# A change to a kernel

A Trainium2 kernel in Tile for eight cores. Each change is traced through the code before it is run; then its result is given, and at the end why.

## The inputs

From the reference program:

~~~python
kernel_name = 'mk_adj_preln_d1_adj_r2_ff9b28'
_drawn_inputs = setup_float32
def setup_float32(seed: int=0):
    np.random.seed(seed)
    _w = jnp.asarray
    def _rec_inputs():
        import jax
        import jax.numpy as jnp
        _gk = jax.random.key(0)
        x = -0.0005963 + 1.001 * jax.random.normal(jax.random.fold_in(_gk, 1), (2048, 256), jnp.float32)
        _w = (1.0 + jnp.arange(2048, dtype=jnp.float32)) ** (-0.5)
        _w = _w / _w.mean()
        _pij = jnp.clip(0.0078125 * _w[:, None] * _w[None, :], 0.0, 1.0)
        _a = jax.random.uniform(jax.random.fold_in(_gk, 2), (2048, 2048)) < _pij
        _af = _a.astype(jnp.float32)
        adj = _af
        return (x, adj)
    x, adj = _rec_inputs()
    def _L0_gnn_setup():
        import jax, jax.numpy as jnp
        import numpy as np
        N = 3072
        D_IN = 256
        D_OUT = 256
        DENSITY = 0.005
        key = jax.random.key(0)
        ks = jax.random.split(key, 12)
        x = jax.random.normal(ks[0], (N, D_IN), dtype=jnp.float32)
        adj_a = (jax.random.uniform(ks[1], (N, N)) < DENSITY).astype(jnp.float32)
        adj_b = (jax.random.uniform(ks[2], (N, N)) < DENSITY).astype(jnp.float32)
        W_sa = jax.random.normal(ks[3], (D_IN, D_OUT), dtype=jnp.float32) * (1.414 / np.sqrt(D_IN + D_OUT))
        a_sa = jax.random.normal(ks[4], (1, 2 * D_OUT), dtype=jnp.float32) * (1.414 / np.sqrt(1 + 2 * D_OUT))
        stdv = 1.0 / np.sqrt(D_OUT)
        W_gcnb = jax.random.uniform(ks[5], (D_IN, D_OUT), minval=-stdv, maxval=stdv, dtype=jnp.float32)
        b_gcnb = jax.random.uniform(ks[6], (D_OUT,), minval=-stdv, maxval=stdv, dtype=jnp.float32)
        s = 1.0 / np.sqrt(2 * D_IN)
        Wa = jax.random.uniform(ks[7], (1, 2 * D_IN), minval=-s, maxval=s, dtype=jnp.float32)
        ba = jax.random.uniform(ks[8], (1,), minval=-s, maxval=s, dtype=jnp.float32)
        Wb = jax.random.uniform(ks[9], (1, 2 * D_IN), minval=-s, maxval=s, dtype=jnp.float32)
        bb = jax.random.uniform(ks[10], (1,), minval=-s, maxval=s, dtype=jnp.float32)
        return {'x': x, 'adj_a': adj_a, 'adj_b': adj_b, 'W_sa': W_sa, 'a_sa': a_sa, 'W_gcnb': W_gcnb, 'b_gcnb': b_gcnb, 'Wa': Wa, 'ba': ba, 'Wb': Wb, 'bb': bb}
    _L0_gnn_all = _L0_gnn_setup()
    _L0_gnn_in = {k: v for k, v in _L0_gnn_all.items() if k in ('W_sa', 'a_sa', 'W_gcnb', 'b_gcnb', 'Wa', 'ba', 'Wb', 'bb')}
    del _L0_gnn_all
    return {'x': x, 'adj': adj, 'L0_gnn_W_sa': _L0_gnn_in['W_sa'], 'L0_gnn_a_sa': _L0_gnn_in['a_sa'], 'L0_gnn_W_gcnb': _L0_gnn_in['W_gcnb'], 'L0_gnn_b_gcnb': _L0_gnn_in['b_gcnb'], 'L0_gnn_Wa': _L0_gnn_in['Wa'], 'L0_gnn_ba': _L0_gnn_in['ba'], 'L0_gnn_Wb': _L0_gnn_in['Wb'], 'L0_gnn_bb': _L0_gnn_in['bb']}
def setup_float32(seed=0):
    import zlib
    import numpy as np
    out = dict(_drawn_inputs(seed))
    spreads = {}
    factors = {'L0_gnn_W_sa': 2.942, 'L0_gnn_a_sa': 8.0, 'L0_gnn_b_gcnb': 23.426, 'L0_gnn_Wa': 4.262}
    for name, (base, spread) in spreads.items():
        noise = np.random.default_rng([zlib.crc32(name.encode()), seed]).standard_normal(out[name].shape)
        drawn = base * np.exp(spread * noise) if base else spread * noise
        out[name] = jnp.asarray(drawn.astype(out[name].dtype))
    for name, factor in factors.items():
        out[name] = (out[name] * factor).astype(out[name].dtype)
    return out
def setup_inputs():
    return {k: jnp.asarray(v).astype(jnp.bfloat16) for k, v in setup_float32(0).items()}
~~~

## The kernel

This version passes the check below.

~~~python
from concourse import mybir
from concourse.masks import make_identity
F32 = mybir.dt.float32
BF = mybir.dt.bfloat16
F16 = mybir.dt.float16
OP = mybir.AluOpType
ACT = mybir.ActivationFunctionType
C8 = ("core_a", "core_b", "hbm")
def input_shard_spec():
    return {"x": (C8, None), "adj": (C8, None)}
def kernel(tc, ins, outs):
    nc = tc.nc
    x, adj, out = ins["x"], ins["adj"], outs[0]
    W_sa, a_sa, W_g, b_g = ins["L0_gnn_W_sa"], ins["L0_gnn_a_sa"], ins["L0_gnn_W_gcnb"], ins["L0_gnn_b_gcnb"]
    Wa, ba, Wb, bb = ins["L0_gnn_Wa"], ins["L0_gnn_ba"], ins["L0_gnn_Wb"], ins["L0_gnn_bb"]
    D = 256
    with tc.sbuf_pool(name="sb", bufs=1) as p, tc.psum_pool(name="pt", bufs=2) as ptp, \
            tc.psum_pool(name="acc", bufs=1) as accp, tc.psum_pool(name="misc", bufs=2) as mp:
        xs = p.tile([128, 2, D], BF, name="xs")
        nc.sync.dma_start(out=xs[:], in_=x[:, :].rearrange("(t p) d -> p t d", p=128))
        rows = p.tile([1, 512 * 3 + 256 + 2], BF, name="rows")
        nc.scalar.dma_start(out=rows[:, 0:512], in_=a_sa[:, :])
        wsa = p.tile([128, 2, D], BF, name="wsa")
        nc.scalar.dma_start(out=wsa[:], in_=W_sa[:, :].rearrange("(k p) d -> p k d", p=128))
        ad = p.tile([128, 2, 2048], BF, name="ad")
        av = adj[:, :].rearrange("(t p) j -> p t j", p=128)
        for k in range(4):
            nc.sync.dma_start(out=ad[:, :, k * 512:(k + 1) * 512], in_=av[:, :, k * 512:(k + 1) * 512])
        nc.scalar.dma_start(out=rows[:, 512:1024], in_=Wa[:, :])
        nc.scalar.dma_start(out=rows[:, 1024:1536], in_=Wb[:, :])
        nc.gpsimd.dma_start(out=rows[:, 1536:1792], in_=b_g[:].unsqueeze(0))
        nc.gpsimd.dma_start(out=rows[:, 1792:1793], in_=ba[:].unsqueeze(0))
        nc.gpsimd.dma_start(out=rows[:, 1793:1794], in_=bb[:].unsqueeze(0))
        wg = p.tile([128, 2, 258], BF, name="wg")
        nc.scalar.dma_start(out=wg[:, :, 0:256], in_=W_g[:, :].rearrange("(k p) d -> p k d", p=128))
        ident = p.tile([128, 128], BF, name="ident")
        make_identity(nc, ident[:])
        ones = p.tile([128, 128], BF, name="ones")
        nc.vector.memset(ones[:], 1.0)
        inv32 = p.tile([128, 1], BF, name="inv32")
        nc.vector.memset(inv32[:], 1.0 / 32)
        wsaT = p.tile([128, 2, D], BF, name="wsaT")
        pw = mp.tile([128, 2, D], BF, name="pw", tag="misc")
        for k in range(2):
            for ko in range(2):
                nc.tensor.transpose(pw[:, ko, k * 128:(k + 1) * 128], wsa[:, k, ko * 128:(ko + 1) * 128], ident[:])
        nc.vector.tensor_copy(wsaT[:], pw[:])
        parep = mp.tile([128, 2, 129], F32, name="parep", tag="misc")
        for ko in range(2):
            nc.tensor.matmul(parep[:, ko, 0:128], rows[0:1, ko * 128:(ko + 1) * 128], ones[0:1, 0:128], start=True, stop=True)
            nc.tensor.matmul(parep[:, ko, 128:129], rows[0:1, 256 + ko * 128:256 + (ko + 1) * 128], ones[0:1, 0:1], start=True, stop=True)
        arep = p.tile([128, 2, 129], BF, name="arep")
        nc.vector.tensor_copy(arep[:], parep[:])
        pwl = mp.tile([128, 2, 129], F32, name="pwl", tag="misc")
        for k in range(2):
            for ko in range(2):
                nc.tensor.matmul(pwl[:, k, :], wsaT[:, ko, k * 128:(k + 1) * 128], arep[:, ko, :], start=(ko == 0), stop=(ko == 1))
        wl = p.tile([128, 2, 128], BF, name="wl")
        wcol = p.tile([128, 2, 4], BF, name="wcol")
        nc.vector.tensor_copy(wl[:], pwl[:, :, 0:128])
        nc.vector.tensor_copy(wcol[:, :, 0:1], pwl[:, :, 128:129])
        nc.vector.tensor_copy(wcol[:, :, 1:2], pwl[:, :, 0:1])
        pg = mp.tile([128, 8], F32, name="pg", tag="misc")
        for n, base in enumerate((512, 1024)):
            for q in range(4):
                nc.tensor.matmul(pg[:, n * 4 + q:n * 4 + q + 1], rows[0:1, base + q * 128:base + (q + 1) * 128], ones[0:1, 0:1], start=True, stop=True)
        pgv = pg[:].rearrange("p (n h k) -> p h k n", n=2, h=2)
        nc.vector.tensor_copy(wg[:, :, 256:258], pgv[:, 0])
        nc.vector.tensor_copy(wcol[:, :, 2:4], pgv[:, 1])
        st = p.tile([128, 2, 6], F32, name="st")
        mv = p.tile([128, 2, 2], F32, name="mv")
        rstd = p.tile([128, 2], F32, name="rstd")
        hn = p.tile([128, 2, D], BF, name="hn")
        mine32 = p.tile([128, 260], F32, name="mine32")
        mine = mine32[:].bitcast(BF)
        for t in range(2):
            nc.vector.bn_stats(st[:, t, :], xs[:, t, :])
            nc.vector.bn_aggr(mv[:, t, :], st[:, t, :])
        ve = p.tile([128, 2], F32, name="ve")
        mh = p.tile([128, 2], F32, name="mh")
        nc.vector.memset(mh[:], -0.5)
        nc.vector.tensor_scalar_add(ve[:], mv[:, :, 1], 1e-5)
        nc.gpsimd.tensor_tensor(rstd[:], ve[:], mh[:], op=OP.pow)
        for t in range(2):
            nc.vector.tensor_scalar(hn[:, t, :], xs[:, t, :], mv[:, t, 0:1], rstd[:, t:t + 1], op0=OP.subtract, op1=OP.mult)
        h = mine[:, 0:512].rearrange("p (t d) -> p t d", t=2)
        nc.vector.tensor_scalar_max(mine[:, 0:512], hn[:].rearrange("p t d -> p (t d)"), 0.0)
        hT = p.tile([128, 2, 256], BF, name="hT")
        ph = mp.tile([128, 2, 256], BF, name="ph", tag="misc")
        for t in range(2):
            for k in range(2):
                nc.tensor.transpose(ph[:, k, t * 128:(t + 1) * 128], h[:, t, k * 128:(k + 1) * 128], ident[:])
        nc.vector.tensor_copy(hT[:], ph[:])
        prow = mp.tile([128, 2, 4], F32, name="prow", tag="misc")
        for t in range(2):
            for k in range(2):
                nc.tensor.matmul(prow[:, t, :], hT[:, k, t * 128:(t + 1) * 128], wcol[:, k, :], start=(k == 0), stop=(k == 1))
        mf = mine32[:, 256:260]
        nc.vector.tensor_scalar_mul(mf[:, 0:2], prow[:, :, 0], 100.0 / 99.0)
        nc.vector.tensor_scalar_mul(mf[:, 2:4], prow[:, :, 0], 1.0 / 99.0)
        rsc = p.tile([128, 2, 4], F32, name="rsc")
        nc.vector.tensor_copy(rsc[:], prow[:])
        every32 = p.tile([128, 8, 260], F32, name="every32")
        every = every32[:].bitcast(BF)
        with tc.collective(replica_groups=[list(range(8))], shared_outs=[every32[:]], sems=1) as cc:
            (recv,) = cc.sems
            inc = cc.remote_dma_broadcast_einops(every32[:], mine32[:], remote_sem=recv, repeat="R p f -> S p R f")
            cc.wait_inc(recv, inc, acquire=[every32[:]])
        psl = accp.tile([128, 256], F32, name="psl")
        for k in range(2):
            nc.tensor.matmul(psl[:], wl[:, k, :], hT[:, k, :], start=(k == 0), stop=(k == 1))
        adT = p.tile([128, 16, 256], BF, name="adT")
        for k in range(4):
            pt = ptp.tile([128, 4, 256], BF, name="pt", tag="pt")
            for q in range(4):
                for ih in range(2):
                    c = (k * 4 + q) * 128
                    nc.tensor.transpose(pt[:, q, ih * 128:(ih + 1) * 128], ad[:, ih, c:c + 128], ident[:])
            if k % 2:
                nc.scalar.copy(adT[:, k * 4:(k + 1) * 4, :], pt[:])
            else:
                nc.vector.tensor_copy(adT[:, k * 4:(k + 1) * 4, :], pt[:])
        AH = accp.tile([128, 2, 256], F32, name="AH")
        EH = accp.tile([128, 2, 256], F32, name="EH")
        RS = accp.tile([128, 256], F32, name="RS")
        def hs(jt, k):
            return every[:, jt // 2, (jt % 2) * 256 + k * 128:(jt % 2) * 256 + (k + 1) * 128]
        for k in range(2):
            for jt in range(16):
                nc.tensor.matmul(AH[:, k, :], hs(jt, k), adT[:, jt, :], start=(jt == 0), stop=(jt == 15))
        SL = p.tile([128, 256], F16, name="SL")
        nc.vector.tensor_copy(SL[:], psl[:])
        M = p.tile([128, 16, 256], F16, name="M")
        X = p.tile([128, 16, 256], BF, name="X")
        Q = p.tile([128, 16, 256], BF, name="Q")
        ET = p.tile([128, 16, 256], BF, name="ET")
        for g in range(4):
            nc.vector.tensor_scalar(Q[:, 4 * g:4 * g + 4, :], adT[:, 4 * g:4 * g + 4, :], 0.0, None, op0=OP.not_equal)
        for jt in range(16):
            ef = every32[:, jt // 2, 256:260]
            t = jt % 2
            nc.vector.tensor_scalar(M[:, jt, :], SL[:], ef[:, t:t + 1], ef[:, 2 + t:3 + t], op0=OP.add, op1=OP.max)
            if jt % 4 == 3:
                g = slice(jt - 3, jt + 1)
                nc.scalar.activation(X[:, g, :], M[:, g, :], ACT.Exp, scale=-0.99)
                nc.vector.tensor_tensor(ET[:, g, :], X[:, g, :], Q[:, g, :], op=OP.mult)
        for jt in range(16):
            for k in range(2):
                nc.tensor.matmul(EH[:, k, :], hs(jt, k), ET[:, jt, :], start=(jt == 0 and k == 0), stop=(jt == 15 and k == 1))
            nc.tensor.matmul(RS[:], ones[:], ET[:, jt, :], start=(jt == 0), stop=(jt == 15))
        AHs = p.tile([128, 2, 256], BF, name="AHs")
        EHs = p.tile([128, 2, 256], BF, name="EHs")
        RSs = p.tile([128, 256], F32, name="RSs")
        nc.scalar.copy(AHs[:], AH[:])
        nc.vector.tensor_copy(EHs[:], EH[:])
        nc.scalar.copy(RSs[0:1, :], RS[0:1, :])
        one1 = p.tile([1, 1], F32, name="one1")
        nc.vector.memset(one1[:], 1.0)
        y = p.tile([128, 2, D], BF, name="y")
        eps = p.tile([128, 2], F32, name="eps")
        lneps = p.tile([128, 1], F32, name="lneps")
        nc.vector.memset(lneps[:], -11.512925464970229)
        nc.scalar.activation(eps[:], rsc[:, :, 1], ACT.Exp, scale=0.01, bias=lneps[:])
        xh = p.tile([128, 2, D], F32, name="xh")
        nc.vector.tensor_scalar_add(xh[:], xs[:], 0.5)
        for ih in range(2):
            i0, i1 = ih * 128, (ih + 1) * 128
            pb = ptp.tile([128, 258], F32, name="pb", tag="pt")
            nc.tensor.matmul(pb[:], ones[0:1, 0:128], rows[:, 1536:1794], start=True, stop=False)
            for k in range(2):
                nc.tensor.matmul(pb[:], AHs[:, k, i0:i1], wg[:, k, :], start=False, stop=(k == 1))
            pa = mp.tile([128, 257], F32, name="pa", tag="misc")
            for k in range(2):
                nc.tensor.matmul(pa[:, 0:256], EHs[:, k, i0:i1], wsa[:, k, :], start=(k == 0), stop=(k == 1))
            nc.tensor.matmul(pa[:, 256:257], RSs[0:1, i0:i1], one1[:], start=True, stop=True)
            sc = p.tile([128, 8], F32, name="sc%d" % ih)
            nc.vector.tensor_tensor(sc[:, 0:2], pb[:, 256:258], rsc[:, ih, 2:4], op=OP.add)
            nc.scalar.activation(sc[:, 2:4], sc[:, 0:2], ACT.Tanh, scale=0.5)
            nc.vector.tensor_scalar(sc[:, 4:6], sc[:, 2:4], 0.5, 0.5, op0=OP.mult, op1=OP.add)
            nc.vector.tensor_tensor(sc[:, 6:7], pa[:, 256:257], eps[:, ih:ih + 1], op=OP.add)
            nc.vector.reciprocal(sc[:, 6:7], sc[:, 6:7])
            nc.vector.tensor_tensor(sc[:, 7:8], sc[:, 4:5], sc[:, 6:7], op=OP.mult)
            z1 = p.tile([128, D], F32, name="z1%d" % ih)
            nc.scalar.activation(z1[:], pb[:, 0:256], ACT.Copy, scale=sc[:, 5:6])
            z = p.tile([128, D], F32, name="z%d" % ih)
            nc.vector.scalar_tensor_tensor(z[:], pa[:, 0:256], sc[:, 7:8], z1[:], op0=OP.mult, op1=OP.add)
            th = p.tile([128, D], F32, name="th%d" % ih)
            nc.scalar.activation(th[:], z[:], ACT.Tanh, scale=0.5)
            nc.vector.scalar_tensor_tensor(y[:, ih, :], th[:], 0.5, xh[:, ih, :], op0=OP.mult, op1=OP.add)
        oall = p.tile([128, 8, 512], BF, name="oall")
        with tc.collective(replica_groups=[list(range(8))], shared_outs=[oall[:]], sems=1) as cc:
            (recv,) = cc.sems
            inc = cc.remote_dma_broadcast_einops(oall[:], y[:].rearrange("p t d -> p (t d)"), remote_sem=recv, repeat="R p f -> S p R f")
            cc.wait_inc(recv, inc, acquire=[oall[:]])
        ov = out[:, :].rearrange("(r t p) d -> p r t d", r=8, t=2)
        oa = oall[:].rearrange("p r (t d) -> p r t d", t=2)
        nc.sync.dma_start(out=ov[:, 0:4], in_=oa[:, 0:4])
        nc.scalar.dma_start(out=ov[:, 4:8], in_=oa[:, 4:8])
~~~

## The check

Each version is built for the chip and then run in the instruction-level simulator with its race detector on. The run must end, and the outputs must be finite and agree with the reference within bounds. A version can fail by a data race, a semaphore race, a deadlock, NaN or inf, wrong values, a read of memory that it has not written, or a refusal by the build. The simulator fills memory that was never written with NaN and refuses most reads of bytes that still belong to an earlier tile. Tile gives a tile its slot at its first write; tiles of one tag take their slots in the order in which the code first writes them, while other ready work may be reordered; a deadlock over slots is found when the kernel is built.

## Change 1, to the kernel above

~~~diff
--- before.py
+++ after.py
@@ -1,5 +1,6 @@
 from concourse import mybir
 from concourse.masks import make_identity
+from concourse.libnrt import logical_to_physical_core_id, PhysicalAddress, get_dma_mask_from_physical
 F32 = mybir.dt.float32
 BF = mybir.dt.bfloat16
 F16 = mybir.dt.float16
@@ -17,182 +18,244 @@
     with tc.sbuf_pool(name="sb", bufs=1) as p, tc.psum_pool(name="pt", bufs=2) as ptp, \
             tc.psum_pool(name="acc", bufs=1) as accp, tc.psum_pool(name="misc", bufs=2) as mp:
         xs = p.tile([128, 2, D], BF, name="xs")
+        rows = p.tile([1, 512 * 3 + 256 + 2], BF, name="rows")
+        wsa = p.tile([128, 2, D], BF, name="wsa")
+        ad = [p.tile([128, 2, 512], BF, name="ad%d" % k) for k in range(4)]
+        wg = p.tile([128, 2, 258], BF, name="wg")
+        av = adj[:, :].rearrange("(t p) j -> p t j", p=128)
         nc.sync.dma_start(out=xs[:], in_=x[:, :].rearrange("(t p) d -> p t d", p=128))
-        rows = p.tile([1, 512 * 3 + 256 + 2], BF, name="rows")
         nc.scalar.dma_start(out=rows[:, 0:512], in_=a_sa[:, :])
-        wsa = p.tile([128, 2, D], BF, name="wsa")
         nc.scalar.dma_start(out=wsa[:], in_=W_sa[:, :].rearrange("(k p) d -> p k d", p=128))
-        ad = p.tile([128, 2, 2048], BF, name="ad")
-        av = adj[:, :].rearrange("(t p) j -> p t j", p=128)
         for k in range(4):
-            nc.sync.dma_start(out=ad[:, :, k * 512:(k + 1) * 512], in_=av[:, :, k * 512:(k + 1) * 512])
-        nc.scalar.dma_start(out=rows[:, 512:1024], in_=Wa[:, :])
-        nc.scalar.dma_start(out=rows[:, 1024:1536], in_=Wb[:, :])
-        nc.gpsimd.dma_start(out=rows[:, 1536:1792], in_=b_g[:].unsqueeze(0))
-        nc.gpsimd.dma_start(out=rows[:, 1792:1793], in_=ba[:].unsqueeze(0))
-        nc.gpsimd.dma_start(out=rows[:, 1793:1794], in_=bb[:].unsqueeze(0))
-        wg = p.tile([128, 2, 258], BF, name="wg")
-        nc.scalar.dma_start(out=wg[:, :, 0:256], in_=W_g[:, :].rearrange("(k p) d -> p k d", p=128))
+            nc.sync.dma_start(out=ad[k][:], in_=av[:, :, k * 512:(k + 1) * 512])
+        nc.sync.dma_start(out=rows[:, 512:1024], in_=Wa[:, :])
+        nc.sync.dma_start(out=rows[:, 1024:1536], in_=Wb[:, :])
+        nc.sync.dma_start(out=rows[:, 1536:1792], in_=b_g[:].unsqueeze(0))
+        nc.sync.dma_start(out=rows[:, 1792:1793], in_=ba[:].unsqueeze(0))
+        nc.sync.dma_start(out=rows[:, 1793:1794], in_=bb[:].unsqueeze(0))
+        epst = p.tile([128, 1], F32, name="epst")
+        nc.vector.memset(epst[:], 1e-5)
+        sq = p.tile([128, 4], F32, name="sq")
+        nc.scalar.activation(sq[:, 2:3], epst[:], ACT.Sqrt)
+        ones = p.tile([128, 256], BF, name="ones")
+        nc.vector.memset(ones[:], 1.0)
         ident = p.tile([128, 128], BF, name="ident")
         make_identity(nc, ident[:])
-        ones = p.tile([128, 128], BF, name="ones")
-        nc.vector.memset(ones[:], 1.0)
         inv32 = p.tile([128, 1], BF, name="inv32")
         nc.vector.memset(inv32[:], 1.0 / 32)
+        lneps = p.tile([128, 1], F32, name="lneps")
+        nc.vector.memset(lneps[:], -11.512925464970229)
+        AH = accp.tile([128, 2, 256], F32, name="AH")
+        EH = [accp.tile([128, 2, 128], F32, name="EH%d" % i) for i in range(2)]
+        RS = accp.tile([128, 256], F32, name="RS")
+        def warm(n):
+            for _ in range(n):
+                nc.tensor.matmul(RS[:], ones[:, 0:128], ones[:], start=True, stop=True)
+        st = p.tile([128, 2, 6], F32, name="st")
+        mv = p.tile([128, 2, 2], F32, name="mv")
+        rstd = p.tile([128, 2], F32, name="rstd")
+        g = p.tile([128, 2, D], BF, name="g")
+        h = [p.tile([128, D], BF, name="h%d" % t) for t in range(2)]
+        nc.vector.bn_stats(st[:, 0, :], xs[:, 0, :])
+        nc.vector.bn_aggr(mv[:, 0, :], st[:, 0, :])
+        nc.scalar.activation(sq[:, 0:1], mv[:, 0, 1:2], ACT.Sqrt, bias=epst[:])
+        nc.vector.bn_stats(st[:, 1, :], xs[:, 1, :])
+        nc.vector.tensor_scalar(g[:, 0, :], xs[:, 0, :], mv[:, 0, 0:1], 0.0, op0=OP.subtract, op1=OP.max)
+        nc.vector.bn_aggr(mv[:, 1, :], st[:, 1, :])
+        nc.scalar.activation(sq[:, 1:2], mv[:, 1, 1:2], ACT.Sqrt, bias=epst[:])
+        nc.vector.reciprocal(rstd[:, 0:1], sq[:, 0:1])
+        nc.vector.tensor_scalar_mul(h[0][:], g[:, 0, :], rstd[:, 0:1])
+        nc.vector.tensor_scalar(g[:, 1, :], xs[:, 1, :], mv[:, 1, 0:1], 0.0, op0=OP.subtract, op1=OP.max)
+        nc.vector.reciprocal(rstd[:, 1:2], sq[:, 1:2])
+        nc.vector.tensor_scalar_mul(h[1][:], g[:, 1, :], rstd[:, 1:2])
+        nc.scalar.activation(sq[:, 3:4], sq[:, 1:2], ACT.Exp, scale=0.0)
+        warm(6)
+        parep = mp.tile([128, 2, 129], F32, name="parep", tag="misc")
+        for ko in range(2):
+            nc.tensor.matmul(parep[:, ko, 0:128], rows[0:1, ko * 128:(ko + 1) * 128], ones[0:1, 0:128], start=True, stop=True)
+            nc.tensor.matmul(parep[:, ko, 128:129], rows[0:1, 256 + ko * 128:256 + (ko + 1) * 128], ones[0:1, 0:1], start=True, stop=True)
+        arep = p.tile([128, 2, 129], BF, name="arep")
+        nc.scalar.copy(arep[:], parep[:])
         wsaT = p.tile([128, 2, D], BF, name="wsaT")
         pw = mp.tile([128, 2, D], BF, name="pw", tag="misc")
         for k in range(2):
             for ko in range(2):
                 nc.tensor.transpose(pw[:, ko, k * 128:(k + 1) * 128], wsa[:, k, ko * 128:(ko + 1) * 128], ident[:])
-        nc.vector.tensor_copy(wsaT[:], pw[:])
-        parep = mp.tile([128, 2, 129], F32, name="parep", tag="misc")
-        for ko in range(2):
-            nc.tensor.matmul(parep[:, ko, 0:128], rows[0:1, ko * 128:(ko + 1) * 128], ones[0:1, 0:128], start=True, stop=True)
-            nc.tensor.matmul(parep[:, ko, 128:129], rows[0:1, 256 + ko * 128:256 + (ko + 1) * 128], ones[0:1, 0:1], start=True, stop=True)
-        arep = p.tile([128, 2, 129], BF, name="arep")
-        nc.vector.tensor_copy(arep[:], parep[:])
+        nc.scalar.copy(wsaT[:], pw[:])
+        warm(2)
         pwl = mp.tile([128, 2, 129], F32, name="pwl", tag="misc")
         for k in range(2):
             for ko in range(2):
                 nc.tensor.matmul(pwl[:, k, :], wsaT[:, ko, k * 128:(k + 1) * 128], arep[:, ko, :], start=(ko == 0), stop=(ko == 1))
-        wl = p.tile([128, 2, 128], BF, name="wl")
-        wcol = p.tile([128, 2, 4], BF, name="wcol")
-        nc.vector.tensor_copy(wl[:], pwl[:, :, 0:128])
-        nc.vector.tensor_copy(wcol[:, :, 0:1], pwl[:, :, 128:129])
-        nc.vector.tensor_copy(wcol[:, :, 1:2], pwl[:, :, 0:1])
-        pg = mp.tile([128, 8], F32, name="pg", tag="misc")
-        for n, base in enumerate((512, 1024)):
-            for q in range(4):
-                nc.tensor.matmul(pg[:, n * 4 + q:n * 4 + q + 1], rows[0:1, base + q * 128:base + (q + 1) * 128], ones[0:1, 0:1], start=True, stop=True)
-        pgv = pg[:].rearrange("p (n h k) -> p h k n", n=2, h=2)
-        nc.vector.tensor_copy(wg[:, :, 256:258], pgv[:, 0])
-        nc.vector.tensor_copy(wcol[:, :, 2:4], pgv[:, 1])
-        st = p.tile([128, 2, 6], F32, name="st")
-        mv = p.tile([128, 2, 2], F32, name="mv")
-        rstd = p.tile([128, 2], F32, name="rstd")
-        hn = p.tile([128, 2, D], BF, name="hn")
-        mine32 = p.tile([128, 260], F32, name="mine32")
-        mine = mine32[:].bitcast(BF)
-        for t in range(2):
-            nc.vector.bn_stats(st[:, t, :], xs[:, t, :])
-            nc.vector.bn_aggr(mv[:, t, :], st[:, t, :])
-        ve = p.tile([128, 2], F32, name="ve")
-        mh = p.tile([128, 2], F32, name="mh")
-        nc.vector.memset(mh[:], -0.5)
-        nc.vector.tensor_scalar_add(ve[:], mv[:, :, 1], 1e-5)
-        nc.gpsimd.tensor_tensor(rstd[:], ve[:], mh[:], op=OP.pow)
-        for t in range(2):
-            nc.vector.tensor_scalar(hn[:, t, :], xs[:, t, :], mv[:, t, 0:1], rstd[:, t:t + 1], op0=OP.subtract, op1=OP.mult)
-        h = mine[:, 0:512].rearrange("p (t d) -> p t d", t=2)
-        nc.vector.tensor_scalar_max(mine[:, 0:512], hn[:].rearrange("p t d -> p (t d)"), 0.0)
+        wl = p.tile([128, 2, 129], BF, name="wl")
+        nc.scalar.copy(wl[:], pwl[:])
         hT = p.tile([128, 2, 256], BF, name="hT")
         ph = mp.tile([128, 2, 256], BF, name="ph", tag="misc")
         for t in range(2):
             for k in range(2):
-                nc.tensor.transpose(ph[:, k, t * 128:(t + 1) * 128], h[:, t, k * 128:(k + 1) * 128], ident[:])
+                nc.tensor.transpose(ph[:, k, t * 128:(t + 1) * 128], h[t][:, k * 128:(k + 1) * 128], ident[:])
         nc.vector.tensor_copy(hT[:], ph[:])
-        prow = mp.tile([128, 2, 4], F32, name="prow", tag="misc")
+        warm(2)
+        prow = mp.tile([128, 2, 2], F32, name="prow", tag="misc")
         for t in range(2):
             for k in range(2):
-                nc.tensor.matmul(prow[:, t, :], hT[:, k, t * 128:(t + 1) * 128], wcol[:, k, :], start=(k == 0), stop=(k == 1))
-        mf = mine32[:, 256:260]
-        nc.vector.tensor_scalar_mul(mf[:, 0:2], prow[:, :, 0], 100.0 / 99.0)
-        nc.vector.tensor_scalar_mul(mf[:, 2:4], prow[:, :, 0], 1.0 / 99.0)
+                nc.tensor.matmul(prow[:, t, :], hT[:, k, t * 128:(t + 1) * 128], wl[:, k, 127:129], start=(k == 0), stop=(k == 1))
+        sr = p.tile([128, 4], F32, name="sr")
+        nc.vector.tensor_scalar_mul(sr[:, 0:2], prow[:, :, 1], 100.0 / 99.0)
+        nc.vector.tensor_scalar_mul(sr[:, 2:4], prow[:, :, 1], 1.0 / 99.0)
+        psl = mp.tile([128, 256], F32, name="psl", tag="misc")
+        for k in range(2):
+            nc.tensor.matmul(psl[:], wl[:, k, 0:128], hT[:, k, :], start=(k == 0), stop=(k == 1))
+        SL = p.tile([128, 256], F16, name="SL")
+        nc.scalar.copy(SL[:], psl[:])
         rsc = p.tile([128, 2, 4], F32, name="rsc")
-        nc.vector.tensor_copy(rsc[:], prow[:])
-        every32 = p.tile([128, 8, 260], F32, name="every32")
-        every = every32[:].bitcast(BF)
-        with tc.collective(replica_groups=[list(range(8))], shared_outs=[every32[:]], sems=1) as cc:
-            (recv,) = cc.sems
-            inc = cc.remote_dma_broadcast_einops(every32[:], mine32[:], remote_sem=recv, repeat="R p f -> S p R f")
-            cc.wait_inc(recv, inc, acquire=[every32[:]])
-        psl = accp.tile([128, 256], F32, name="psl")
-        for k in range(2):
-            nc.tensor.matmul(psl[:], wl[:, k, :], hT[:, k, :], start=(k == 0), stop=(k == 1))
-        adT = p.tile([128, 16, 256], BF, name="adT")
-        for k in range(4):
-            pt = ptp.tile([128, 4, 256], BF, name="pt", tag="pt")
-            for q in range(4):
+        nc.scalar.copy(rsc[:, :, 1], prow[:, :, 0])
+        adT = p.tile([128, 2, 8, 256], BF, name="adT")
+        Q = p.tile([128, 2, 8, 256], BF, name="Q")
+        def adj_part(k):
+            pt = ptp.tile([128, 2, 2, 256], BF, name="pt", tag="pt")
+            for r in range(2):
+                for t in range(2):
+                    for ih in range(2):
+                        c = (r * 2 + t) * 128
+                        nc.tensor.transpose(pt[:, t, r, ih * 128:(ih + 1) * 128], ad[k][:, ih, c:c + 128], ident[:])
+            sl = adT[:, :, 2 * k:2 * k + 2, :]
+            if k % 2:
+                nc.scalar.copy(sl, pt[:])
+            else:
+                nc.vector.tensor_copy(sl, pt[:])
+            nc.vector.tensor_scalar(Q[:, :, 2 * k:2 * k + 2, :], sl, 0.0, None, op0=OP.not_equal)
+        hall = [p.tile([128, 8, D], BF, name="hall%d" % t) for t in range(2)]
+        srall = p.tile([128, 8, 4], F32, name="srall")
+        oall = p.tile([128, 2, 8, 256], BF, name="oall")
+        y = p.tile([128, 2, D], BF, name="y")
+        with tc.collective(replica_groups=[list(range(8))], shared_outs=[srall[:], hall[0][:], hall[1][:], oall[:]], sems=5) as cc:
+            s = cc.sems
+            inc = cc.remote_dma_broadcast_einops(srall[:], sr[:], remote_sem=s[0], repeat="R p f -> S p R f")
+            cc.wait_inc(s[0], inc, acquire=[srall[:]])
+            for t in range(2):
+                inc = cc.remote_dma_broadcast_einops(hall[t][:], h[t][:], remote_sem=s[1 + t], repeat="R p f -> S p R f")
+                cc.wait_inc(s[1 + t], inc, acquire=[hall[t][:]])
+            for k in range(4):
+                adj_part(k)
+                warm(2)
+            nc.sync.dma_start(out=wg[:, :, 0:256], in_=W_g[:, :].rearrange("(k p) d -> p k d", p=128))
+            pg = mp.tile([128, 8], F32, name="pg", tag="misc")
+            for n, base in enumerate((512, 1024)):
+                for q in range(4):
+                    nc.tensor.matmul(pg[:, n * 4 + q:n * 4 + q + 1], rows[0:1, base + q * 128:base + (q + 1) * 128], ones[0:1, 0:1], start=True, stop=True)
+            pgv = pg[:].rearrange("p (n h k) -> p h k n", n=2, h=2)
+            wcol = p.tile([128, 2, 2], BF, name="wcol")
+            nc.scalar.copy(wg[:, :, 256:258], pgv[:, 0])
+            nc.scalar.copy(wcol[:], pgv[:, 1])
+            prow2 = mp.tile([128, 2, 2], F32, name="prow2", tag="misc")
+            for t in range(2):
+                for k in range(2):
+                    nc.tensor.matmul(prow2[:, t, :], hT[:, k, t * 128:(t + 1) * 128], wcol[:, k, :], start=(k == 0), stop=(k == 1))
+            nc.scalar.copy(rsc[:, :, 2:4], prow2[:])
+            eps = p.tile([128, 2], F32, name="eps")
+            nc.scalar.activation(eps[:], rsc[:, :, 1], ACT.Exp, scale=0.01, bias=lneps[:])
+            warm(6)
+            def a_part(t):
+                for r in range(8):
+                    for k in range(2):
+                        nc.tensor.matmul(AH[:, k, :], hall[t][:, r, k * 128:(k + 1) * 128], adT[:, t, r, :],
+                                         start=(t == 0 and r == 0 and k == 0), stop=(t == 1 and r == 7 and k == 1))
+            M = p.tile([128, 2, 8, 256], F16, name="M")
+            X = p.tile([128, 2, 8, 256], BF, name="X")
+            ET = p.tile([128, 2, 8, 256], BF, name="ET")
+            def et_part(t, r0, n):
+                for r in range(r0, r0 + n):
+                    nc.vector.tensor_scalar(M[:, t, r, :], SL[:], srall[:, r, t:t + 1], srall[:, r, 2 + t:3 + t], op0=OP.add, op1=OP.max)
+                gs = slice(r0, r0 + n)
+                nc.scalar.activation(X[:, t, gs, :], M[:, t, gs, :], ACT.Exp, scale=-0.99)
+            def tt_part(t, r0, n, eng):
+                gs = slice(r0, r0 + n)
+                eng.tensor_tensor(ET[:, t, gs, :], X[:, t, gs, :], Q[:, t, gs, :], op=OP.mult)
+            et_part(0, 0, 4)
+            et_part(0, 4, 4)
+            tt_part(0, 0, 4, nc.vector)
+            et_part(1, 0, 4)
+            tt_part(0, 4, 4, nc.gpsimd)
+            et_part(1, 4, 4)
+            tt_part(1, 0, 4, nc.vector)
+            tt_part(1, 4, 4, nc.vector)
+            def rs_part(t, r0, cols):
+                for r in range(r0, r0 + 4):
+                    q = r % 4
+                    nc.tensor.matmul(RS[32 * q:32 * q + 32, cols], ones[:, 0:32], ET[:, t, r, cols],
+                                     start=(t == 0 and r < 4 and (cols.start == 0)), stop=(t == 1 and r >= 4), tile_position=(0, 32 * q))
+            def e_part(ih, t, rs):
+                cols = slice(ih * 128, (ih + 1) * 128)
+                for r in rs:
+                    for k in range(2):
+                        nc.tensor.matmul(EH[ih][:, k, :], hall[t][:, r, k * 128:(k + 1) * 128], ET[:, t, r, cols],
+                                         start=(t == 0 and r == 0 and k == 0), stop=(t == 1 and r == 7 and k == 1))
+            a_part(0)
+            a_part(1)
+            AHs = p.tile([128, 2, 256], BF, name="AHs")
+            nc.scalar.copy(AHs[:], AH[:])
+            full = slice(0, 256)
+            xh = p.tile([128, 2, D], F32, name="xh")
+            nc.vector.tensor_scalar_add(xh[:], xs[:], 0.5)
+            z1 = p.tile([128, 2, D], F32, name="z1")
+            scs = []
+            for r0 in (0, 4):
+                rs_part(0, r0, full)
+                e_part(0, 0, range(r0, r0 + 4))
+                e_part(1, 0, range(r0, r0 + 4))
+            for ih in range(2):
+                i0, i1 = ih * 128, (ih + 1) * 128
+                pb = ptp.tile([128, 258], F32, name="pb", tag="pt")
+                nc.tensor.matmul(pb[:], ones[0:1, 0:128], rows[:, 1536:1794], start=True, stop=False)
+                for k in range(2):
+                    nc.tensor.matmul(pb[:], AHs[:, k, i0:i1], wg[:, k, :], start=False, stop=(k == 1))
+                sc = p.tile([128, 8], F32, name="sc%d" % ih)
+                nc.vector.tensor_tensor(sc[:, 0:2], pb[:, 256:258], rsc[:, ih, 2:4], op=OP.add)
+                nc.scalar.activation(sc[:, 2:4], sc[:, 0:2], ACT.Tanh, scale=0.5)
+                nc.vector.tensor_scalar(sc[:, 4:6], sc[:, 2:4], 0.5, 0.5, op0=OP.mult, op1=OP.add)
+                nc.scalar.activation(z1[:, ih, :], pb[:, 0:256], ACT.Copy, scale=sc[:, 5:6])
+                scs.append(sc)
+            rs_part(1, 0, full)
+            e_part(0, 1, range(0, 4))
+            e_part(1, 1, range(0, 4))
+            rs_part(1, 4, full)
+            e_part(0, 1, range(4, 8))
+            e_part(1, 1, range(4, 8))
+            RSs = p.tile([128, 256], BF, name="RSs")
+            nc.vector.tensor_copy(RSs[:], RS[:])
+            EHs = p.tile([128, 2, 2, 128], BF, name="EHs")
+            for ih in range(2):
+                i0, i1 = ih * 128, (ih + 1) * 128
+                sc = scs[ih]
+                nc.scalar.copy(EHs[:, ih, 0, :], EH[ih][:, 0, :])
+                nc.vector.tensor_copy(EHs[:, ih, 1, :], EH[ih][:, 1, :])
+                pa = mp.tile([128, 257], F32, name="pa", tag="misc")
+                nc.tensor.matmul(pa[:, 256:257], RSs[:, i0:i1], inv32[:], start=True, stop=False)
+                for k in range(2):
+                    nc.tensor.matmul(pa[:, 0:256], EHs[:, ih, k, :], wsa[:, k, :], start=False, stop=(k == 1))
+                nc.vector.tensor_tensor(sc[:, 6:7], pa[:, 256:257], eps[:, ih:ih + 1], op=OP.add)
+                nc.vector.reciprocal(sc[:, 6:7], sc[:, 6:7])
+                nc.vector.tensor_tensor(sc[:, 7:8], sc[:, 4:5], sc[:, 6:7], op=OP.mult)
+                z = p.tile([128, D], F32, name="z%d" % ih)
+                nc.vector.scalar_tensor_tensor(z[:], pa[:, 0:256], sc[:, 7:8], z1[:, ih, :], op0=OP.mult, op1=OP.add)
+                th = p.tile([128, D], F32, name="th%d" % ih)
+                nc.scalar.activation(th[:], z[:], ACT.Tanh, scale=0.5)
+                nc.vector.scalar_tensor_tensor(y[:, ih, :], th[:], 0.5, xh[:, ih, :], op0=OP.mult, op1=OP.add)
+            nc.gpsimd.memset(oall[:], 0.0)
+            for arm in tc.SwitchCoreId([mybir.EngineType.Pool], n=128):
+                rank = arm.logical % 8
+                pd = logical_to_physical_core_id(arm.logical - rank, arm.node_id_4, trn_type="TRN2")
+                dst = PhysicalAddress.from_phys(pd, node_id=arm.node_id_4)
+                mask = get_dma_mask_from_physical(arm.pa.phys, pd)
                 for ih in range(2):
-                    c = (k * 4 + q) * 128
-                    nc.tensor.transpose(pt[:, q, ih * 128:(ih + 1) * 128], ad[:, ih, c:c + 128], ident[:])
-            if k % 2:
-                nc.scalar.copy(adT[:, k * 4:(k + 1) * 4, :], pt[:])
-            else:
-                nc.vector.tensor_copy(adT[:, k * 4:(k + 1) * 4, :], pt[:])
-        AH = accp.tile([128, 2, 256], F32, name="AH")
-        EH = accp.tile([128, 2, 256], F32, name="EH")
-        RS = accp.tile([128, 256], F32, name="RS")
-        def hs(jt, k):
-            return every[:, jt // 2, (jt % 2) * 256 + k * 128:(jt % 2) * 256 + (k + 1) * 128]
-        for k in range(2):
-            for jt in range(16):
-                nc.tensor.matmul(AH[:, k, :], hs(jt, k), adT[:, jt, :], start=(jt == 0), stop=(jt == 15))
-        SL = p.tile([128, 256], F16, name="SL")
-        nc.vector.tensor_copy(SL[:], psl[:])
-        M = p.tile([128, 16, 256], F16, name="M")
-        X = p.tile([128, 16, 256], BF, name="X")
-        Q = p.tile([128, 16, 256], BF, name="Q")
-        ET = p.tile([128, 16, 256], BF, name="ET")
-        for g in range(4):
-            nc.vector.tensor_scalar(Q[:, 4 * g:4 * g + 4, :], adT[:, 4 * g:4 * g + 4, :], 0.0, None, op0=OP.not_equal)
-        for jt in range(16):
-            ef = every32[:, jt // 2, 256:260]
-            t = jt % 2
-            nc.vector.tensor_scalar(M[:, jt, :], SL[:], ef[:, t:t + 1], ef[:, 2 + t:3 + t], op0=OP.add, op1=OP.max)
-            if jt % 4 == 3:
-                g = slice(jt - 3, jt + 1)
-                nc.scalar.activation(X[:, g, :], M[:, g, :], ACT.Exp, scale=-0.99)
-                nc.vector.tensor_tensor(ET[:, g, :], X[:, g, :], Q[:, g, :], op=OP.mult)
-        for jt in range(16):
-            for k in range(2):
-                nc.tensor.matmul(EH[:, k, :], hs(jt, k), ET[:, jt, :], start=(jt == 0 and k == 0), stop=(jt == 15 and k == 1))
-            nc.tensor.matmul(RS[:], ones[:], ET[:, jt, :], start=(jt == 0), stop=(jt == 15))
-        AHs = p.tile([128, 2, 256], BF, name="AHs")
-        EHs = p.tile([128, 2, 256], BF, name="EHs")
-        RSs = p.tile([128, 256], F32, name="RSs")
-        nc.scalar.copy(AHs[:], AH[:])
-        nc.vector.tensor_copy(EHs[:], EH[:])
-        nc.scalar.copy(RSs[0:1, :], RS[0:1, :])
-        one1 = p.tile([1, 1], F32, name="one1")
-        nc.vector.memset(one1[:], 1.0)
-        y = p.tile([128, 2, D], BF, name="y")
-        eps = p.tile([128, 2], F32, name="eps")
-        lneps = p.tile([128, 1], F32, name="lneps")
-        nc.vector.memset(lneps[:], -11.512925464970229)
-        nc.scalar.activation(eps[:], rsc[:, :, 1], ACT.Exp, scale=0.01, bias=lneps[:])
-        xh = p.tile([128, 2, D], F32, name="xh")
-        nc.vector.tensor_scalar_add(xh[:], xs[:], 0.5)
-        for ih in range(2):
-            i0, i1 = ih * 128, (ih + 1) * 128
-            pb = ptp.tile([128, 258], F32, name="pb", tag="pt")
-            nc.tensor.matmul(pb[:], ones[0:1, 0:128], rows[:, 1536:1794], start=True, stop=False)
-            for k in range(2):
-                nc.tensor.matmul(pb[:], AHs[:, k, i0:i1], wg[:, k, :], start=False, stop=(k == 1))
-            pa = mp.tile([128, 257], F32, name="pa", tag="misc")
-            for k in range(2):
-                nc.tensor.matmul(pa[:, 0:256], EHs[:, k, i0:i1], wsa[:, k, :], start=(k == 0), stop=(k == 1))
-            nc.tensor.matmul(pa[:, 256:257], RSs[0:1, i0:i1], one1[:], start=True, stop=True)
-            sc = p.tile([128, 8], F32, name="sc%d" % ih)
-            nc.vector.tensor_tensor(sc[:, 0:2], pb[:, 256:258], rsc[:, ih, 2:4], op=OP.add)
-            nc.scalar.activation(sc[:, 2:4], sc[:, 0:2], ACT.Tanh, scale=0.5)
-            nc.vector.tensor_scalar(sc[:, 4:6], sc[:, 2:4], 0.5, 0.5, op0=OP.mult, op1=OP.add)
-            nc.vector.tensor_tensor(sc[:, 6:7], pa[:, 256:257], eps[:, ih:ih + 1], op=OP.add)
-            nc.vector.reciprocal(sc[:, 6:7], sc[:, 6:7])
-            nc.vector.tensor_tensor(sc[:, 7:8], sc[:, 4:5], sc[:, 6:7], op=OP.mult)
-            z1 = p.tile([128, D], F32, name="z1%d" % ih)
-            nc.scalar.activation(z1[:], pb[:, 0:256], ACT.Copy, scale=sc[:, 5:6])
-            z = p.tile([128, D], F32, name="z%d" % ih)
-            nc.vector.scalar_tensor_tensor(z[:], pa[:, 0:256], sc[:, 7:8], z1[:], op0=OP.mult, op1=OP.add)
-            th = p.tile([128, D], F32, name="th%d" % ih)
-            nc.scalar.activation(th[:], z[:], ACT.Tanh, scale=0.5)
-            nc.vector.scalar_tensor_tensor(y[:, ih, :], th[:], 0.5, xh[:, ih, :], op0=OP.mult, op1=OP.add)
-        oall = p.tile([128, 8, 512], BF, name="oall")
-        with tc.collective(replica_groups=[list(range(8))], shared_outs=[oall[:]], sems=1) as cc:
-            (recv,) = cc.sems
-            inc = cc.remote_dma_broadcast_einops(oall[:], y[:].rearrange("p t d -> p (t d)"), remote_sem=recv, repeat="R p f -> S p R f")
-            cc.wait_inc(recv, inc, acquire=[oall[:]])
-        ov = out[:, :].rearrange("(r t p) d -> p r t d", r=8, t=2)
-        oa = oall[:].rearrange("p r (t d) -> p r t d", t=2)
-        nc.sync.dma_start(out=ov[:, 0:4], in_=oa[:, 0:4])
-        nc.scalar.dma_start(out=ov[:, 4:8], in_=oa[:, 4:8])
+                    if rank:
+                        cc.remote_dma(oall[:, ih, rank], y[:, ih], remote_sem=s[3 + ih], pid=dst.pnc, routing_id=dst.rid, dma_engine_mask=mask)
+                if rank == 0:
+                    for ih in range(2):
+                        tot = sum(bin(get_dma_mask_from_physical(logical_to_physical_core_id(arm.logical + r, arm.node_id_4, trn_type="TRN2"), pd)).count("1") for r in range(1, 8))
+                        cc.wait_inc(s[3 + ih], tot, acquire=[oall[:, ih]])
+            ov = out[:, :].rearrange("(r t p) d -> p t r d", r=8, t=2)
+            for ih in range(2):
+                nc.scalar.dma_start(out=ov[:, ih, 0], in_=y[:, ih])
+                nc.sync.dma_start(out=ov[:, ih, 1:8], in_=oall[:, ih, 1:8])
~~~

### Trace

1. The diff in order.
- Imports: three address helpers.
- Loads: `ad` becomes four tiles. Several small loads move to the sync queue.
- Norm: Sqrt on ScalarE plus reciprocal replaces the Pool power. Tiles `g`, `h[0]`, `h[1]` are new.
- PSUM: `AH`, `EH0`, `EH1` and `RS` sit in the acc pool, and `psl` moves to tag misc. `warm(n)` writes `RS`.
- Weights: `wl` has 129 columns, and `prow` is split into `prow` and `prow2`.
- Adjacency: `adT` and `Q` are reindexed as [t, core].
- Exchange: one collective covers `srall`, `hall[0]`, `hall[1]` and `oall` with five semaphores. Compute lies inside it.
- Row sums: `RS` is built from four column tiles and reduced with `inv32`.
- Ending: a memset of `oall`, sends of `y` to rank 0 in a core switch, and a new output layout.

2. PSUM banks. pt has 2, misc has 2, and acc has `AH` (2*256*4 = 2048 bytes), `EH0`, `EH1`, `RS`, each padded to one bank. The total is 8 of 8. `pt` is 2*2*256*2 = 2048 bytes, so it fits.

3. Do the misc slots form a cycle? First writes run parep 0, pw 1, pwl 0, ph 1, prow 0, psl 1, pg 0, prow2 1, pa 0, pa 1. `pg` needs the readers of `prow`: two DVE multiplies for `sr` and `nc.scalar.copy(rsc[:, :, 1], prow[:, :, 0])`. None needs `pg`. `prow2` needs the `SL` copy, and the last `pa` needs the `rsc[:, :, 2:4]` copy. 23 text follows No cycle.

4. Does the norm give the same value? Row part 0: sq = sqrt(var + 1e-5), rstd = 1/sq, g = max(x - mean, 0), h = g*rstd. As rstd is positive, relu commutes with it. `epst` is memset before its use as bias. `sq[:, 3:4]` is Exp with scale 0 of a written column. Equal up to rounding.

5. Column swap. `arep` holds the first half of `a_sa` replicated in columns 0..127 and the second half in column 128. Thus `wl[:, k, 127:129]` is (first, second). The old order was second, first. `sr` now reads `prow[:, :, 1]`, and `rsc[:, :, 1]` reads `prow[:, :, 0]`. Both follow the swap. `wcol` keeps the two gate columns, read from `prow2` into `rsc[:, :, 2:4]`.

6. Adjacency indices. k=0, r=0, t=0 gives c=0, stored at adT[:, 0, 0]. k=2, r=1, t=0 gives c=256 in `ad[2]`, global tile 10, core 5, stored at index 2*2+1 = 5. k=3, r=1, t=1 gives c=384, tile 15, core 7. `hall[t][:, r]` carries the same rows, and `srall[:, r, t]` and `[2+t]` match `sr`. `X`, `Q` and `ET` share this layout, and Pool multiplies only SBUF operands.

7. Accumulation bits. In `a_part`, start holds only at t=0, r=0, k=0. The Trainium skill's PSUM page says one first_mm clears the whole bank on the written quadrants, so k=1 first overwrites. `EH[ih]` is the same. In `rs_part` r=0..3 start quadrants 0..3 with 32 columns each. r=4 then adds to quadrant 0, and t=1, r=7 ends quadrant 3. Earlier `warm` data in `RS` is cleared by those starts. Column tiles may share a bank on disjoint partitions, as that page quotes.

8. Row-sum scale. Each quadrant holds 32 equal rows of a quarter of the sum. The contraction with 1/32 over 128 partitions gives the total. `pa[:, 256:257]` starts the bank, so the two matmuls without start overwrite, then add columns 0..255.

9. Are the waits matched? s[0], s[1] and s[2] each serve one broadcast with its own `inc`. On rank 0, s[3+ih] waits for the summed engine-mask counts of r = 1..7. Each sender uses `get_dma_mask_from_physical(arm.pa.phys, pd)`, the same function on its own address. One send per rank per semaphore, so the counts agree. Other ranks receive nothing there and wait for nothing.

10. Destination ranges. Rank r sends `y[:, ih]` to `oall[:, ih, rank]`, 256 bf16 elements. Ranks 1..7 fill 1..7, and `y` fills block 0 directly. The output view "p t r d" agrees for rank 0. Other ranks write their own `y` into block 0 and zeros elsewhere, so those outputs are right only if core 0's copy is the one compared. The printed lines do not settle that.

11. Who writes `oall` on rank 0, and in what order? `nc.gpsimd.memset(oall[:], 0.0)` runs on every core, rank 0 included, and covers blocks 1..7. The remote writes from ranks 1..7 target the same bytes of rank 0. Is the memset ahead of them? The collective declares `oall[:]` at its entry, so the peers' permission concerns accesses before it. The memset comes after that entry, inside the block.

12. Does some other chain order it? Rank 3 sends once its `y` is ready. That needs `hall` and `srall`, which need rank 0's broadcasts of `sr` and `h`. Those broadcasts read neither `oall` nor the memset's result, and no semaphore passes from the memset to rank 3. `cc.wait_inc(s[3 + ih], tot, ...)` comes after the memset on rank 0, but that orders the reader, not the arrival. The sends in the arms on ranks 1..7 write a different core's memory than their own local memset does.

13. Could the schedule place rank 0's memset early on Pool? It has no inputs, so it may be hoisted before the broadcasts. Even then the broadcasts wait on no completion of it, though an in-order Pool queue would make a practical collision unlikely and might count as order for the detector. Where the ready signal for `oall` is emitted is not printed. If it follows the memset, the pair closes.

14. Weighing. Slots, banks, indices and counts close. The one access pair with no printed order is rank 0's memset against the peers' writes into `oall`. A late memset would also erase delivered rows, but the unordered pair would be met first. The forecast is a data race on `oall`, with a pass remaining possible through the placement of the ready signal.

Verdict before the run: it fails with a data race (chance of passing: 39 in 100).

### Result

The version deadlocked.

~~~text
concourse.bass_interp.DeadlockException: Deadlock detected!
Tile z1_500 (needed by I-501, InstTensorScalarPtr from kernel.py::241) is waiting for a slot of tag 'z1' (without tag= or offset=, a tile's tag is its name) of pool 'sb' (bufs=1); all of that tag's slots are held by z1_375.
If the tiles on a line above must be live at the same time, raise bufs= for their tag or give some of them another tag.
Core 0, ins I-503, InstActivation from kernel.py::243 deadlocked waiting for instruction I-501, InstTensorScalarPtr from kernel.py::241 to complete in instruction I-503
Core 0, ins I-504, InstTensorScalarPtr from kernel.py::244 deadlocked waiting for instruction I-503, InstActivation from kernel.py::243 to complete in instruction I-504
Core 0, ins I-506, BassTileSwitchBlock from kernel.py::246 deadlocked waiting for instruction I-504, InstTensorScalarPtr from kernel.py::244 to complete in instruction I-506
Core 0, ins I-764, InstDMACopy from kernel.py::261 deadlocked waiting for instruction I-603, InstRemoteWaitInc from kernel.py::257 to complete in instruction I-764
Core 0, ins I-764, InstDMACopy from kernel.py::261 deadlocked waiting for instruction I-559, InstRemoteWaitInc from kernel.py::257 to complete in instruction I-764
Core 0, ins I-764, InstDMACopy from kernel.py::261 dea
~~~

## Trying a fix

The message says that tile z1_500, needed by I-501 at line 241, waits for the only slot of tag 'z1' in pool 'sb', held by z1_375. The change creates `z1 = p.tile([128, 2, D], F32, name="z1")`. The ending creates `z` with `name="z%d" % ih`, which is also "z1" at ih = 1. A tile without `tag=` or `offset=` takes its name as tag, and bufs=1 gives one slot. The multiply-add of I-501 writes `z` and reads `z1[:, 1, :]`, so it needs the slot whose release waits for its own read. I-503 (Tanh), I-504 (the write of `y`) and I-506 (the core switch) follow from it. The old names were "z1%d", hence "z10" and "z11". The message is cut at its end. A repair must give the pair separate tags; renaming the pair tile does so at one place. No other printed name collides within a pool.

~~~diff
--- before.py
+++ after.py
@@ -199,5 +199,5 @@
             xh = p.tile([128, 2, D], F32, name="xh")
             nc.vector.tensor_scalar_add(xh[:], xs[:], 0.5)
-            z1 = p.tile([128, 2, D], F32, name="z1")
+            z1 = p.tile([128, 2, D], F32, name="zgate")
             scs = []
             for r0 in (0, 4):
~~~

With separate tags, I-501 waits for no slot that its own read keeps held. The price is one more SBUF slot of 2048 bytes per partition; the printed large tiles stay far below the capacity. The deadlock hid everything after the build, so rank 0's memset of `oall` inside the collective may now meet the peers' writes as a data race. No printed line orders that pair, so the odds are only moderate. Chance of passing: 50 in 100.

The patched version failed with a data race.

~~~text
concourse.bass_interp.WorkerRaceCondition: Worker process crashed during simulation: 1 (exit code 1)
Worker 1 raised bass_rust.RaceCondition: Multi-core race on oall_222: prior op issued by core 0, current op issued by core 3 (detected on core 0)
WRITE(oall_222) without proper synchronization with prior op WRITE(oall_222) which is core 0 Pool instruction #8, but this WRITE is only synchronized with core 0 Pool instructions through #7.
Prior Instruction I-505 :  PL Memset wait:S[DMAHOSTGEN0_88]>=16 out=[dt.bfloat16@oall_222_set:[[4096, 128], [1, 4096]]] mode=Const constant=0  update:S[Pool_88]++1 layer=timed_kernel
[cut]
~~~

### A second try, on top of the first

The first fault is gone: the build passes and the simulation runs. A fault that it hid now shows, the one that step 11 of the trace found. Core 3's WRITE into oall_222 on core 0 meets I-505, the Pool memset of all 4096 elements. That memset is core 0 Pool instruction #8, and core 3's write is ordered only after Pool instructions through #7. The memset stands after all compute and inside the collective that shares `oall[:]`, so the permission to the peers does not cover it. `cc.wait_inc(s[3 + ih], tot, ...)` orders core 0's later readers, not the arrival of the peers' writes. The message is cut after the prior instruction. A repair must put the memset before the collective's entry, so that the peers' permission follows it. It cannot simply go: ranks 1 to 7 receive nothing in `oall` and still read blocks 1..7 for their output.

~~~diff
--- before.py
+++ after.py
@@ -130,4 +130,5 @@
         oall = p.tile([128, 2, 8, 256], BF, name="oall")
         y = p.tile([128, 2, D], BF, name="y")
+        nc.gpsimd.memset(oall[:], 0.0)
         with tc.collective(replica_groups=[list(range(8))], shared_outs=[srall[:], hall[0][:], hall[1][:], oall[:]], sems=5) as cc:
             s = cc.sems
@@ -243,5 +244,4 @@
                 nc.scalar.activation(th[:], z[:], ACT.Tanh, scale=0.5)
                 nc.vector.scalar_tensor_tensor(y[:, ih, :], th[:], 0.5, xh[:, ih, :], op0=OP.mult, op1=OP.add)
-            nc.gpsimd.memset(oall[:], 0.0)
             for arm in tc.SwitchCoreId([mybir.EngineType.Pool], n=128):
                 rank = arm.logical % 8
~~~

The memset becomes an access of `oall` before the collective, so core 0's permission to the peers should wait for it, and every remote write into `oall` then follows it. It depends on no input, so it adds no cycle, and it takes no new space. The risks left are a hidden fault in the counts on s[3] and s[4], in the copy after the switch, or in the values. The steps on those found none, so a pass is likely. Chance of passing: 80 in 100.

The patched version passed the check.

The pass confirms rename and earlier memset together; the rename alone had already ended the deadlock. It cures both faults in the check; the patched version was not run on a chip. "one more SBUF slot of 2048 bytes" is false: the added slot holds `z` at ih = 1, 256 * 4 = 1024 bytes. "found none" skips step 10, which left the compared core's copy open. "A repair must give the pair separate tags" is too strict, since the message also offers more `bufs=` for the tag. "A repair must put the memset before the collective's entry" is too strict as well: only rank 0 receives in `oall`, so a clearing on ranks 1 to 7 alone would meet no peer's write.

## Why change 1 failed

Two rules decide this case.

The first is the message's own: without `tag=` or `offset=`, a tile's tag is its name, and pool 'sb' has one slot per tag. A slot is freed only after every accessor of the tile that holds it. The multiply-add at `ih = 1` is such an accessor and also the first write of the tile that wants the slot. The trip `ih = 0` uses "z0" and is free. Before the change the names "z0", "z1", "z10" and "z11" were all distinct.

The second showed once the kernel was built. A peer's write into a shared buffer is ordered only after the owner's accesses that its permission, or another chain of waits leading to the send, covers. A wait for received counts orders the owner's later reads and writes, not the arrival of the data. Before the change `oall` had no memset: each of the eight blocks was filled by a broadcast.

On a chip. The build stops while the instructions are being ordered, so no program exists and nothing reaches a chip.

The trace in hindsight. No step visited the SBUF tile names. Step 3 asks only "Do the misc slots form a cycle?" and replays the PSUM tag misc. Step 14's "Slots, banks, indices and counts close" therefore claims more than was checked. Evaluating `"z%d" % ih` at `ih = 1` beside the new `name="z1"` shows the collision.

The race forecast in steps 11 to 14 was real, and the run of the first try reported it. It was not what stopped change 1, because a deadlock over slots is found at the build. Step 12 decides the race and holds. The message does not show whether the hoist that step 13 considers happened: it says only that the peer's write was ordered after Pool instructions through #7, and the memset is #8. The pass of the patched version bears out that a memset before the entry is covered.

Step 9's "wait for nothing" is too strong for ranks 1..7: the reads of `oall` after the switch wait for the largest count that any arm announced, and the join pads the arms that announced less. The banks, the order of the PSUM tags, the adjacency indices and the 1/32 scale recount correctly.

To carry over. When a change renames tiles or adds one in a pool with `bufs=1`, expand every formatted name for each loop value and compare it with all other names and tags in the pool; tiles without `tag=` or `offset=` that have equal names share a tag, and with one slot for that tag an instruction that reads the old tile while first writing the new one can never start. Clear a buffer that peers write before the collective's entry, so that their permission covers the clearing.
